# A change to a kernel

A Trainium2 kernel in raw Bass. Each change is traced through the code before it is run; then its result is given, and at the end why.

## The inputs

From the reference program:

~~~python
kernel_name = 'mk_xattn_ffn_d2_seqx_r4_4a0068'
~~~

The reference program's inputs, by name, type and shape:

~~~text
x: float32 [16, 256, 256]
ctx_1024: float32 [16, 256, 256]
mask_Bx1xSxS2_ik1: int32 [16, 1, 256, 256]
L0_xattn_W_out: float32 [256, 256]
L0_xattn_b_out: float32 [256]
L0_ffn_w1: float32 [1024, 256]
L0_ffn_b1: float32 [1024]
L0_ffn_w2: float32 [256, 1024]
L0_ffn_b2: float32 [256]
L1_xattn_Wq: float32 [256, 256]
L1_xattn_bq: float32 [256]
L1_xattn_Wk: float32 [256, 256]
L1_xattn_bk: float32 [256]
L1_xattn_Wv: float32 [256, 256]
L1_xattn_bv: float32 [256]
L1_xattn_Wo: float32 [256, 256]
L1_xattn_bo: float32 [256]
L1_ffn_Wfc_s: float32 [256, 1024]
L1_ffn_bfc_s: float32 [1024]
L1_ffn_Wproj_s: float32 [1024, 256]
L1_ffn_bproj_s: float32 [256]
L1_ffn_Wr: float32 [256, 8]
L1_ffn_Wfc: float32 [8, 256, 1024]
L1_ffn_bfc: float32 [8, 1024]
L1_ffn_Wproj: float32 [8, 1024, 256]
L1_ffn_bproj: float32 [8, 256]
~~~

## The kernel

This version passes the check below. Parts that the changes do not touch are left out, as marked.

~~~python
from contextlib import ExitStack
import concourse.bass as bass
from concourse import mybir
F32 = mybir.dt.float32
F16 = mybir.dt.float16
BF16 = mybir.dt.bfloat16
I32 = mybir.dt.int32
ALU = mybir.AluOpType
ACT = mybir.ActivationFunctionType
AX = mybir.AxisListType
P = 128
STAGE_FROM = 0
STAGE_TO = 9
def wait(eng, sem, value):
    if isinstance(value, int) and value <= 0:
        return
    eng.wait_ge(sem, value)
def wait_apart(eng, passed, sem, value):
    if isinstance(value, int):
        return wait(eng, sem, value)
    eng.wait_ge(sem, value)
    eng.sem_inc(passed, 1)
class Shape:
    def __init__(self, d):
        self.NB, self.S, self.D = d["x"].shape
        self.NQ = self.S // P
# ... lines 27 to 32 stand in the diff
                        ("rstd", [P, NT]), ("nmr", [P, NT])):
        m[name] = ctx.enter_context(nc.sbuf_tensor(name, shape, F32))
# ... lines 35 to 40 left out
def ln_vector(v, m, X, NT, D, number):
# ... lines 42 to 60 left out
    link(v.tensor_tensor(ln_a[:], ln_a[:], ln_b[:], ALU.mult))
# ... lines 62 to 68 stand in the diff
    SPLIT = 4 * DH
    UNITS = NQ * HP
    SCALE = 1.0 / D ** 0.5
    with ExitStack() as ctx:
        def sb(name, shape, dt=F32):
            return ctx.enter_context(nc.sbuf_tensor(name, shape, dt))
        def sem(name):
            return ctx.enter_context(nc.semaphore(name))
# ... lines 77 to 96 left out
        p_hi = [sb(f"p_hi{s}", [P, 2, NQ, P], F16) for s in range(4)]
        p_lo = [sb(f"p_lo{s}", [P, 2, NQ, P], F16) for s in range(4)]
# ... lines 99 to 104 stand in the diff
        s_mask = [sem(f"mask_in{s}") for s in range(2)]
# ... lines 106 to 130 left out
        s_oT = sem("oT_ready")
# ... lines 132 to 137 stand in the diff
        psum_fill = bank[6]
# ... lines 139 to 143 left out
        def at(b, u, lag):
# ... lines 145 to 149 left out
        def walk(eng, pre, tick):
            pre(0, 0)
            for b in range(2):
                for u in range(UNITS):
                    tick(b, u, b % 2)
            with eng.Fori(1, NB // 2 - 1) as i:
                for s in range(2):
                    for u in range(UNITS):
                        tick(2 * i + s, u, s)
            for b in range(NB - 2, NB):
                for u in range(UNITS):
                    tick(b, u, b % 2)
            for u in range(UNITS - 1):
                tick(NB, u, 0)
        @block.sync
        def _(sp):
            sp.dma_start(ident[:], d["ident"]).then_inc(s_const, 16)
# ... lines 167 to 170 left out
            sp.dma_start(bo_bc[:], d["L0_xattn_b_out"].rearrange("(a n) -> a n", a=1).to_broadcast([P, D])).then_inc(s_const, 16)
            def load(b, s):
                wait(sp, s_klo, b - 1)
# ... lines 174 to 184 stand in the diff
            pool.tensor_copy(ident16[:], ident[:]).then_inc(s_id16, 1)
# ... lines 186 to 188 left out
            def pre(b, s):
                b1 = b + 1
                pool.wait_ge(s_ctx[s], 8 * (b - s) + 16)
                wait_apart(pool, s_passed_p, s_PV, UNITS * (b - 1))
                pool.tensor_copy(k_split[s][:, :, :, 0, :], ctx_rows[s][:].rearrange("p t (h e) -> p t h e", h=H)).then_inc(s_khi, 1)
                pool.wait_ge(s_khi, b1)
# ... lines 195 to 200 left out
                wait_apart(pool, s_passed_p, s_fillT, 4 * (b - 1))
# ... lines 202 to 205 left out
                pool.wait_ge(s_qhi, b1)
                pool.tensor_tensor(q_split[s][:, :, :, 2, :], q_rows[s][:].rearrange("p t (h e) -> p t h e", h=H),
                                   q_split[s][:, :, :, 0, :], ALU.subtract).then_inc(s_qlo, 1)
                wait_apart(pool, s_passed_p, s_qlo, b1)
# ... lines 210 to 220 stand in the diff
            act.preload_act_table(ACT.Exp)
            def pre(b, s):
                pass
            def tick(b, u, s):
                w = at(b, u, 0)
                if w:
# ... lines 227 to 230 left out
                    for j in range(2):
                        h = 2 * (u % HP) + j
                        ins = act.activation(probs[p][:, j, :], scores[p][:, j, :], ACT.Exp, bias=neg_max[p][:, j:j + 1],
                                             scale=SCALE, accum_out=row_sum[u // HP][:, h:h + 1])
# ... lines 235 to 396 left out
def quant_mlp(nc, d, g, X, ident, banks):
    NT, D = g.NT, g.D
    FF = d["L0_ffn_w1"].shape[0]
    J = FF // P
    KC = D // P
    TPC = 4
    NC = NT // TPC
    CW = TPC * P
    with ExitStack() as ctx:
        def sb(name, shape, dt=F32):
            return ctx.enter_context(nc.sbuf_tensor(name, shape, dt))
        def sem(name):
            return ctx.enter_context(nc.semaphore(name))
        ln = g.ln
        xn = sb("xn", [P, NT, D])
# ... lines 412 to 414 left out
        w1 = sb("w1", [P, J, D])
        w2 = sb("w2", [P, KC, FF])
# ... lines 417 to 420 left out
        b1 = sb("b1", [P, J])
# ... lines 422 to 448 left out
        hf = [sb(f"hf{i}", [P, 2, CW]) for i in range(2)]
# ... lines 450 to 624 left out
        def _(v):
# ... lines 626 to 714 left out
            def output(c, i, first):
                v.wait_ge(m_y, c + 1)
                if not first:
                    v.wait_ge(m_xa, c - 1)
                v.tensor_tensor(y[i][:], banks[2][:].rearrange("p (t c) -> p t c", t=TPC),
                                scale2[:].rearrange("p (t c) -> p t c", t=1).to_broadcast([P, TPC, D]), ALU.mult).then_inc(m_ys, 1)
# ... lines 721 to 727 left out
            with v.Fori(2, NC // 2) as n:
                hidden(2 * n, 0, False)
                output(2 * n - 1, 1, False)
# ... lines 731 to 738 stand in the diff
    TOPK = 6
    BIG = 1e30
    with ExitStack() as ctx:
        def sb(name, shape, dt=F32):
            return ctx.enter_context(nc.sbuf_tensor(name, shape, dt))
        def sem(name):
            return ctx.enter_context(nc.semaphore(name))
# ... lines 746 to 780 left out
        first = sb("first", [NB, 1])
        top = sb("top", [NB, 1])
        total = sb("total", [NB, 1])
# ... lines 784 to 798 stand in the diff
# ... lines 799 to 827 left out
        def walk(eng, tick):
            for b in range(2):
                tick(b, b)
            with eng.Fori(1, NB // 2 - 1) as i:
                for s in range(2):
                    tick(2 * i + s, s)
            for b in range(NB - 2, NB + 1):
                tick(b, b % 2)
        def known(b):
            return isinstance(b, int)
        @block.sync
        def _(sp):
# ... lines 840 to 844 left out
            sp.dma_start(bo2_bc[:], d["L1_xattn_bo"].rearrange("(a n) -> a n", a=1).to_broadcast([P, D])).then_inc(c_w, 16)
# ... lines 846 to 851 left out
# ... lines 852 to 889 stand in the diff
            for q in range(4):
                for k in range(NQ):
                    n = NB // 4
                    src = bass.AP(tensor=lag_dram.tensor, offset=q * n * 2 * S + S - P - k * P, ap=[[1, P], [2 * S, n], [1, S]])
                    sp.dma_start(mixT[:, q * n:(q + 1) * n, k, :], src).then_inc(c_mx[q], 16)
# ... lines 895 to 897 left out
        def _(pool):
# ... lines 899 to 905 left out
            with pool.Fori(0, NT) as T:
# ... lines 907 to 917 stand in the diff
                if not (known(b) and b >= NB):
                    act.wait_ge(c_pr, b + 1)
                    wait(act, c_df, b - 1)
# ... lines 921 to 935 stand in the diff
        @block.tensor
        def _(pe):
# ... lines 938 to 1014 left out
        def _(v):
# ... lines 1016 to 1027 left out
            def copy_zf(b):
# ... lines 1029 to 1043 stand in the diff
                for t in range(NQ):
                    T = NQ * b + t
                    ins = v.tensor_scalar(xr[s][:, t, :], X[:, T, :], ln["rstd"][:, bass.ts(T, 1)], ln["nmr"][:, bass.ts(T, 1)],
                                          ALU.mult, ALU.add)
                ins.then_inc(c_xr, 1)
            def products(b, s):
                v.wait_ge(c_xf, b + 1)
                wait(v, c_sm, b - 1)
# ... lines 1052 to 1098 left out
            with v.Fori(0, NT // 4) as i:
                for q in range(4):
                    T = 4 * i + q
                    v.wait_ge(c_mo, T + 1)
                    v.tensor_tensor(X[:, T, :], X[:, T, :], banks[q][:, 0:D], ALU.add).then_inc(c_xa, 1)
def moe(nc, d, g, X, ident, banks, halves_dram):
    NB, S, D, NQ, NT = g.NB, g.S, g.D, g.NQ, g.NT
    NE, _, F = d["L1_ffn_Wfc"].shape
    KC, J = D // P, F // P
    SLOT = 256
    ST = SLOT // P
    PICKS = 2
    NSLOT = (PICKS * NT * P + NE * (SLOT - 1)) // SLOT
    MOST = NT * P // SLOT
# ... lines 1113 to 1118 stand in the diff
        def sem(name):
            return ctx.enter_context(nc.semaphore(name))
        slots_x = nc.dram_tensor("slots_x", [NSLOT * SLOT, D], F32).ap()
# ... lines 1122 to 1128 stand in the diff
        ones = sb("moe_ones", [P, P])
# ... lines 1130 to 1132 left out
        lT = [sb(f"lT{i}", [NE, 4 * P]) for i in range(2)]
# ... lines 1134 to 1138 left out
        base = sb("moe_base", [P, NT, NE])
        peak = [sb(f"moe_peak{i}", [P, NT]) for i in range(PICKS)]
        pick = sb("moe_pick", [P, NT])
        gate = [sb(f"gate{i}", [P, NT]) for i in range(PICKS)]
# ... lines 1143 to 1146 left out
        start = sb("start", [P, NE + 1])
# ... lines 1148 to 1173 stand in the diff
        e_p = sem("prefix_in_psum")
# ... lines 1175 to 1193 stand in the diff
        block = ctx.enter_context(nc.Block())
        def walk(eng, tick):
            for s in range(2):
                tick(s, s)
            with eng.Fori(1, NSLOT // 2) as i:
                for p in range(2):
                    tick(2 * i + p, p)
            for s in range(2 * (NSLOT // 2), NSLOT + 1):
                tick(s, s % 2)
# ... lines 1203 to 1208 stand in the diff
            sp.dma_start(before[:], d["before"]).then_inc(e_c, 16)
# ... lines 1210 to 1256 stand in the diff
            pool.wait_ge(e_set, 1)
            pool.memset(ones[:], 1.0).then_inc(e_set, 1)
            pool.wait_ge(e_pos, PICKS)
            pool.wait_ge(e_zero, 16)
            for T in range(NT):
# ... lines 1262 to 1267 stand in the diff
                for q in range(PICKS):
# ... lines 1269 to 1336 stand in the diff
            for c in range(NT // TPC):
# ... lines 1338 to 1434 stand in the diff
                ins.then_inc(e_v, 1)
# ... lines 1436 to 1441 left out
            v.wait_ge(e_lt, NT // TPC)
# ... lines 1443 to 1462 left out
            while step < NT:
# ... lines 1464 to 1466 left out
                src, step, n = dst, 2 * step, n + 1
# ... lines 1468 to 1474 left out
            v.tensor_scalar(slot_e[:], slot_ef[:], 1.0, None, ALU.subtract).then_inc(e_slot, 1)
            link(v.tensor_tensor(base[:], src[:], total[:], ALU.subtract))
            link(v.tensor_tensor(base[:].rearrange("p t e -> p (t e)"), base[:].rearrange("p t e -> p (t e)"), banks[2][:, 0:NT * NE], ALU.add))
            link(v.scalar_tensor_tensor(base[:], over(start[:, 0:NE], full, 1), float(SLOT), base[:], ALU.mult, ALU.add))
            for q in range(PICKS):
# ... lines 1480 to 1511 stand in the diff
    with ExitStack() as ctx:
# ... lines 1513 to 1515 left out
        X = ctx.enter_context(nc.sbuf_tensor("X", [P, g.NT, g.D], F32))
        ident = ctx.enter_context(nc.sbuf_tensor("ident", [P, P], F32))
        banks = [ctx.enter_context(nc.psum_tensor(f"banks{i}", [P, 1024], F32)) for i in range(4)]
# ... lines 1519 to 1527 stand in the diff
    with ExitStack() as ctx:
        s_out = ctx.enter_context(nc.semaphore("out_stored"))
        block = ctx.enter_context(nc.Block())
        @block.sync
        def _(sp):
            sp.dma_start(out.rearrange("b (t p) c -> p (b t) c", p=P), X[:]).then_inc(s_out, 16)
            sp.wait_ge(s_out, 16)
# ... lines 1535 to 1546 left out
    scale = 1.0 / (S * D)
# ... lines 1548 to 1561 left out
    SLOT = 256
# ... lines 1563 to 1586 left out
    NE, D, F = arrays["L1_ffn_Wfc"].shape
# ... lines 1588 to 1591 left out
    shape = arrays["x"].shape
# ... lines 1593 to 1596 left out
~~~

## The check

Each version is built for the chip and then run in the instruction-level simulator with its race detector on. The run must end, and the outputs must be finite and agree with the reference within bounds. A version can fail by a data race, a semaphore race, a deadlock, NaN or inf, wrong values, a read of memory that it has not written, or a refusal by the build. The simulator fills memory that was never written with NaN and refuses most reads of bytes that still belong to an earlier tile.

## Change 1, to the kernel above

~~~diff
--- before.py
+++ after.py
@@ -27,6 +27,7 @@
         self.NT = self.NB * self.NQ
 EPS = 1e-5
 LN_STEPS = 12
+WSCALE = 256.0
 def ln_memory(ctx, nc, NT):
     m = {}
     for name, shape in (("stats", [P, NT, 6]), ("ln_a", [P, NT]), ("ln_b", [P, NT]), ("ln_std", [P, NT]),
@@ -62,7 +63,7 @@
     link(v.tensor_scalar(ln_a[:], ln_a[:], -0.5, 1.5, ALU.mult, ALU.add))
     link(v.tensor_tensor(rstd[:], rstd[:], ln_a[:], ALU.mult))
     link(v.scalar_tensor_tensor(nmr[:], nmr[:], -0.5, rstd[:], ALU.mult, ALU.mult))
-def attention(nc, d, g, X, ident, banks):
+def attention(nc, d, g, X, ident, banks, halves_dram):
     NB, S, D, NQ, NT = g.NB, g.S, g.D, g.NQ, g.NT
     H, DH = 16, 16
     HP = H // 2
@@ -99,6 +100,10 @@
         o_sum = sb("o_sum", [P, H, DH])
         o_rows = [sb(f"o_rows{s}", [P, D]) for s in range(2)]
         oT = sb("oT", [P, 2, P])
+        NE, _, F = d["L1_ffn_Wfc"].shape
+        HALF = D * F // P
+        w_in = [sb(f"w_in{s}", [P, HALF]) for s in range(2)]
+        w_cut = [sb(f"w_cut{s}", [P, 2, HALF], F16) for s in range(2)]
         s_const = sem("const_in")
         s_x = sem("x_in")
         s_ctx = [sem(f"ctx_in{s}") for s in range(2)]
@@ -132,6 +137,9 @@
         s_op = sem("projected")
         s_xadd = sem("x_added")
         s_passed_v, s_passed_p = g.passed_vector, g.passed_pool
+        s_wi = [sem(f"moe_half_in{s}") for s in range(2)]
+        s_wc = sem("moe_half_cut")
+        s_ws = [sem(f"moe_half_stored{s}") for s in range(2)]
         psum_s = bank[0:2]
         psum_t = bank[2:4]
         psum_o = bank[4:6]
@@ -174,11 +182,35 @@
                 sp.dma_start(ctx_rows[s][:], ctx_view[:, b, :, :]).then_inc(s_ctx[s], 16)
                 wait(sp, s_mb, b - 1)
                 sp.dma_start(mask_int[s][:], mask_view[:, b, :, :]).then_inc(s_mask[s], 16)
+            def load_half(e, s):
+                wait(sp, s_wc, 3 * (2 * e + s - 1))
+                if isinstance(e, int) and e == NE:
+                    src = (d["L1_ffn_Wfc_s"].rearrange("(k p) f -> p k f", p=P) if s == 0 else
+                           d["L1_ffn_Wproj_s"].rearrange("(j p) c -> p j c", p=P))
+                else:
+                    src = (d["L1_ffn_Wfc"][bass.ds(e, 1)].rearrange("o (k p) f -> p (o k) f", p=P) if s == 0 else
+                           d["L1_ffn_Wproj"][bass.ds(e, 1)].rearrange("o (j p) c -> p (o j) c", p=P))
+                sp.dma_start(w_in[s][:].rearrange("p (k f) -> p k f", k=src.shape[1]), src).then_inc(s_wi[s], 16)
+            def store_half(e, s):
+                sp.wait_ge(s_wc, 3 * (2 * e + s + 1))
+                sp.dma_start(halves_dram[bass.ds(2 * e + s, 1)].rearrange("o p n -> p (o n)"),
+                             w_cut[s][:].rearrange("p a n -> p (a n)")).then_inc(s_ws[s], 16)
             for b in range(2):
                 load(b, b)
+                load_half(0, b)
             with sp.Fori(1, NB // 2) as i:
                 for s in range(2):
                     load(2 * i + s, s)
+                    load_half(i, s)
+                    store_half(i - 1, s)
+            for e in range(NB // 2, NE + 1):
+                for s in range(2):
+                    load_half(e, s)
+                    store_half(e - 1, s)
+            for s in range(2):
+                store_half(NE, s)
+            for s in range(2):
+                sp.wait_ge(s_ws[s], 16 * (NE + 1))
         @block.gpsimd
         def _(pool):
             pool.wait_ge(s_const, 48)
@@ -210,11 +242,23 @@
                 for t in range(NQ):
                     ins = pool.tensor_copy(q_split[s][:, t, :, 1:4:2, :], q_split[s][:, t, :, 0:3:2, :])
                 ins.then_inc(s_qdup, 1)
+            def cut(n, s):
+                wait_apart(pool, s_passed_p, s_wi[s], 8 * (n - s) + 16)
+                wait_apart(pool, s_passed_p, s_ws[s], 8 * (n - s))
+                pool.tensor_scalar(w_in[s][:], w_in[s][:], WSCALE, None, ALU.mult).then_inc(s_wc, 1)
+                wait_apart(pool, s_passed_p, s_wc, 3 * n + 1)
+                pool.tensor_copy(w_cut[s][:, 0, :], w_in[s][:]).then_inc(s_wc, 1)
+                pool.wait_ge(s_wc, 3 * n + 2)
+                pool.tensor_tensor(w_cut[s][:, 1, :], w_in[s][:], w_cut[s][:, 0, :], ALU.subtract).then_inc(s_wc, 1)
             for b in range(2):
                 pre(b, b)
+                cut(b, b)
             with pool.Fori(1, NB // 2) as i:
                 for s in range(2):
                     pre(2 * i + s, s)
+                    cut(2 * i + s, s)
+            for n in range(NB, 2 * (NE + 1)):
+                cut(n, n % 2)
         @block.scalar
         def _(act):
             ln_scalar(act, ln, NT, 0)
@@ -731,8 +775,7 @@
                 hidden(2 * n + 1, 1, False)
                 output(2 * n, 0, False)
             output(NC - 1, 1, False)
-WSCALE = 256.0
-def autocorrelation(nc, d, g, X, ident, banks, halves_dram):
+def autocorrelation(nc, d, g, X, ident, banks):
     NB, S, D, NQ, NT = g.NB, g.S, g.D, g.NQ, g.NT
     KC = D // P
     DZ = D + 1
@@ -784,15 +827,6 @@
         lag_w = sb("lag_w", [NB, 2, S])
         lag_e = sb("lag_e", [NB, S])
         mixT = sb("mixT", [P, NB, NQ, S])
-        NE, _, F = d["L1_ffn_Wfc"].shape
-        HALF = KC * F
-        place = mixT[:].rearrange("p b q s -> p (b q s)")
-        w_in = [place[:, s * HALF:(s + 1) * HALF] for s in range(2)]
-        w_cut = [place[:, (2 + s) * HALF:(3 + s) * HALF].bitcast(F16).rearrange("p (a n) -> p a n", a=2) for s in range(2)]
-        c_wi = [sem(f"moe_weights_in{s}") for s in range(2)]
-        c_wh = sem("weights_high")
-        c_wl = sem("weights_low")
-        c_wst = [sem(f"weights_stored{s}") for s in range(2)]
         lag_dram = nc.dram_tensor("lag_weights", [NB, 2 * S], F32).ap()
         c_w = sem("c_weights_in")
         c_ctx = [sem(f"c_ctx_in{s}") for s in range(2)]
@@ -852,38 +886,11 @@
             def load(b, s):
                 wait(sp, c_tr, b - 1)
                 sp.dma_start(ctx_in[s][:], rows[:, b, :, :]).then_inc(c_ctx[s], 16)
-            def load_weights(i, s):
-                wait(sp, c_wl, 2 * i + s - 1)
-                if known(i) and i == NE:
-                    src = (d["L1_ffn_Wfc_s"].rearrange("(k p) f -> p k f", p=P) if s == 0 else
-                           d["L1_ffn_Wproj_s"].rearrange("(j p) c -> p j c", p=P))
-                else:
-                    src = (d["L1_ffn_Wfc"][bass.ds(i, 1)].rearrange("o (k p) f -> p (o k) f", p=P) if s == 0 else
-                           d["L1_ffn_Wproj"][bass.ds(i, 1)].rearrange("o (j p) c -> p (o j) c", p=P))
-                sp.dma_start(w_in[s].rearrange("p (k f) -> p k f", k=src.shape[1]), src).then_inc(c_wi[s], 16)
-            def store_weights(i, s):
-                sp.wait_ge(c_wl, 2 * i + s + 1)
-                sp.dma_start(halves_dram[bass.ds(2 * i + s, 1)].rearrange("o p n -> p (o n)"),
-                             w_cut[s].rearrange("p a n -> p (a n)")).then_inc(c_wst[s], 16)
-            for s in range(2):
-                load(s, s)
-                load_weights(0, s)
-            for s in range(2):
-                load(2 + s, s)
-                load_weights(1, s)
-                store_weights(0, s)
-            with sp.Fori(2, NB // 2) as i:
+            for b in range(2):
+                load(b, b)
+            with sp.Fori(1, NB // 2) as i:
                 for s in range(2):
                     load(2 * i + s, s)
-                    load_weights(i, s)
-                    store_weights(i - 1, s)
-            for s in range(2):
-                load_weights(NE, s)
-                store_weights(NE - 1, s)
-            for s in range(2):
-                store_weights(NE, s)
-            for s in range(2):
-                sp.wait_ge(c_wst[s], 16 * (NE + 1))
             sp.wait_ge(c_lw, 2)
             sp.dma_start(lag_dram, lag_w[:].rearrange("b a s -> b (a s)")).then_inc(c_ls, 16)
             sp.wait_ge(c_ls, 16)
@@ -907,11 +914,6 @@
                 pool.tensor_tensor(X[:, T, :], X[:, T, :], bias_bc[:], ALU.add).then_inc(c_xb, 1)
         @block.scalar
         def _(act):
-            def high(n, s):
-                act.wait_ge(c_wi[s], 8 * (n - s) + 16)
-                if not (known(n) and n < 2):
-                    act.wait_ge(c_wst[s], 8 * (n - s))
-                act.activation(w_cut[s][:, 0, :], w_in[s], ACT.Copy, scale=WSCALE).then_inc(c_wh, 1)
             def tick(b, s):
                 if not (known(b) and b + 1 >= NB):
                     columns(b + 1, 1 - s)
@@ -921,15 +923,12 @@
                     act.activation(z[s][:], banks[1][:].rearrange("p (t c) -> p t c", t=NQ)[:, :, 0:DZ], ACT.Copy).then_inc(c_z, 1)
                     act.activation(vp[:, bass.ts(b, NQ), :], banks[2][:].rearrange("p (t c) -> p t c", t=NQ)[:, :, 0:D],
                                    ACT.Copy).then_inc(c_vp, 1)
-                    high(b, s)
             def columns(b, s):
                 act.wait_ge(c_tr, b + 1)
                 wait(act, c_pr, b - 1)
                 act.activation(ctxT[s][:].rearrange("p k t -> p (k t)"), banks[0][:, s * 512:(s + 1) * 512], ACT.Copy).then_inc(c_cT, 1)
             columns(0, 0)
             walk(act, tick)
-            for s in range(2):
-                high(2 * NE + s, s)
             ln_scalar(act, ln, NT, 2)
             act.wait_ge(c_tp, 1)
             act.activation(lag_e[:], work[:], ACT.Exp, bias=top[:, 0:1], scale=1.0, accum_out=total[:]).then_inc(c_ex, 1)
@@ -1029,15 +1028,8 @@
                 v.wait_ge(c_df, b + 1)
                 v.tensor_tensor(zf[:, b, :, :], banks[3][:].rearrange("p (t c) -> p t c", t=NQ)[:, :, 0:DZ], zf_bias[:], ALU.add)\
                  .then_inc(c_zf, 1)
-            def low(n, s):
-                v.wait_ge(c_wh, n + 1)
-                v.scalar_tensor_tensor(w_cut[s][:, 1, :], w_in[s], WSCALE, w_cut[s][:, 0, :], ALU.mult, ALU.subtract).then_inc(c_wl, 1)
-            with v.Fori(0, NB // 2) as i:
-                for s in range(2):
-                    copy_zf(2 * i + s)
-                    low(2 * i + s, s)
-            for s in range(2):
-                low(2 * NE + s, s)
+            with v.Fori(0, NB) as b:
+                copy_zf(b)
             ln_vector(v, ln, X, NT, D, 2)
             def normalised(b, s):
                 wait(v, c_xf, b - 1)
@@ -1113,6 +1105,8 @@
     TPC = 4
     CHUNKS = NT // ST
     RING = 8
+    EARLY = CHUNKS // 2
+    LATE = CHUNKS - EARLY
     with ExitStack() as ctx:
         def sb(name, shape, dt=F32):
             return ctx.enter_context(nc.sbuf_tensor(name, shape, dt))
@@ -1122,7 +1116,8 @@
         slots_y = nc.dram_tensor("slots_y", [NSLOT * SLOT, D], F32).ap()
         ln = g.ln
         xn = sb("moe_xn", [P, NT, D])
-        xnT = sb("moe_xnT", [P, KC, NT * P])
+        xT32 = [sb(f"moe_xT32_{i}", [P, KC, 4 * P]) for i in range(2)]
+        xnT = sb("moe_xnT", [P, 2, KC, NT * P], F16)
         zeros = sb("zeros", [P, D])
         wr = sb("wr", [P, KC, NE])
         before = sb("before", [P, P])
@@ -1148,26 +1143,28 @@
         cmp_s = sb("cmp_s", [P, NSLOT, NE])
         slot_ef = sb("slot_ef", [P, NSLOT])
         slot_e = sb("slot_e", [P, NSLOT], I32)
-        w1 = [sb(f"moe_w1_{i}", [P, KC, F]) for i in range(2)]
-        w2 = [sb(f"moe_w2_{i}", [P, J, D]) for i in range(2)]
+        w1 = [sb(f"moe_w1_{i}", [P, 2, KC, F], F16) for i in range(2)]
+        w2 = [sb(f"moe_w2_{i}", [P, 2, J, D], F16) for i in range(2)]
         b1 = [sb(f"moe_b1_{i}", [P, J]) for i in range(2)]
         b2 = [sb(f"moe_b2_{i}", [P, D]) for i in range(2)]
         rows = [sb(f"moe_rows{i}", [P, ST, D]) for i in range(2)]
-        rT = [sb(f"moe_rT{i}", [P, KC, SLOT]) for i in range(2)]
-        hT = [sb(f"moe_hT{i}", [P, J, SLOT]) for i in range(2)]
+        rT = [sb(f"moe_rT{i}", [P, 2, KC, SLOT], F16) for i in range(2)]
+        hf = [sb(f"moe_hf{i}", [P, J, SLOT]) for i in range(2)]
+        hT = [sb(f"moe_hT{i}", [P, 2, J, SLOT], F16) for i in range(2)]
         y = [sb(f"moe_y{i}", [P, ST, D]) for i in range(2)]
-        ring = [sb(f"moe_ring{i}", [P, D]) for i in range(RING)]
+        ring = [xn[:, i, :] for i in range(RING)]
         e_c = sem("moe_constants_in")
         e_set = sem("moe_constants_set")
         e_zero = sem("slots_zeroed")
         e_v = sem("moe_vector_step")
         e_xn = sem("moe_xn_ready")
         e_t = sem("moe_xn_transposed")
-        e_tc = sem("moe_xnT_copied")
+        e_tc = sem("moe_xT32_copied")
+        e_xh = sem("moe_xnT_high")
+        e_xl = sem("moe_xnT_low")
         e_l = sem("logits_in_psum")
         e_lc = sem("logits_copied")
         e_lt = sem("logits_transposed")
-        e_lr = sem("logits_ready")
         e_d = sem("gate_difference")
         e_e = sem("gate_exp_ready")
         e_m = sem("picks_ready")
@@ -1175,19 +1172,19 @@
         e_pos = sem("positions_ready")
         e_slot = sem("slot_experts_ready")
         e_sc = sem("rows_scattered")
-        e_w = [sem(f"moe_weights_in{i}") for i in range(2)]
+        e_w1 = [sem(f"moe_w1_in{i}") for i in range(2)]
+        e_w2 = [sem(f"moe_w2_in{i}") for i in range(2)]
         e_r = [sem(f"moe_rows_in{i}") for i in range(2)]
         e_rt = sem("rows_transposed")
-        e_rc = sem("rows_copied")
+        e_rh = sem("rT_high")
+        e_rl = sem("rT_low")
         e_f = sem("moe_hidden_in_psum")
         e_g = sem("moe_gelu_done")
+        e_hh = sem("moe_hidden_high")
+        e_hl = sem("moe_hidden_low")
         e_o = sem("moe_output_in_psum")
-        e_y = sem("moe_y_ready")
+        e_y = sem("moe_output_taken")
         e_st = [sem(f"moe_y_stored{i}") for i in range(2)]
-        e_f2 = sem("shared_hidden_in_psum")
-        e_g2 = sem("shared_gelu_done")
-        e_o2 = sem("shared_output_in_psum")
-        e_y2 = sem("shared_added")
         e_ga = [sem(f"rows_gathered{i}") for i in range(RING)]
         e_ad = sem("gathered_added")
         e_b = sem("shared_bias_added")
@@ -1203,6 +1200,10 @@
         def known(s):
             return isinstance(s, int)
         SHARED = NSLOT % 2
+        assert SHARED == 1 and EARLY % 2 == 0 and LATE % 2 == 0
+        def weights_loaded(s, p):
+            return 32 * (1 + p) + 16 * (s - p)
+        OUT = [banks[2][:, p * 512:(p + 1) * 512] for p in range(2)]
         @block.sync
         def _(sp):
             sp.dma_start(wr[:], d["L1_ffn_Wr"].rearrange("(k p) e -> p k e", p=P)).then_inc(e_c, 16)
@@ -1210,47 +1211,67 @@
             sp.dma_start(e_rank[:], d["e_rank"]).then_inc(e_c, 16)
             sp.dma_start(e_table[:], d["e_table"]).then_inc(e_c, 16)
             sp.dma_start(s_table[:], d["s_table"]).then_inc(e_c, 16)
+            def shared1():
+                sp.dma_start(w1[SHARED][:].rearrange("p a k f -> p (a k f)"), halves_dram[2 * NE]).then_inc(e_w1[SHARED], 16)
+                sp.dma_start(b1[SHARED][:], d["moe_b1s"]).then_inc(e_w1[SHARED], 16)
+            def shared2():
+                sp.dma_start(w2[SHARED][:].rearrange("p a j c -> p (a j c)"), halves_dram[2 * NE + 1]).then_inc(e_w2[SHARED], 16)
+                sp.dma_start(b2[SHARED][:], d["L1_ffn_bproj_s"].rearrange("(a n) -> a n", a=1).to_broadcast([P, D])).then_inc(e_w2[SHARED], 16)
+            shared1()
+            shared2()
             sp.wait_ge(e_set, 1)
             n = NSLOT * SLOT // P
             sp.dma_start(slots_x.rearrange("(p n) c -> p n c", p=P), zeros[:].rearrange("p (n c) -> p n c", n=1).to_broadcast([P, n, D]))\
               .then_inc(e_zero, 16)
-            def weights(s, p):
-                wait(sp, e_y, s - 1)
-                sp.wait_ge(e_slot, 1)
-                e = sp.value_load(slot_e[0:1, bass.ts(s, 1)], min_val=0, max_val=NE - 1)
-                sp.dma_start(w1[p][:], d["L1_ffn_Wfc"][bass.ds(e, 1)].rearrange("o (k p) f -> p (o k) f", p=P)).then_inc(e_w[p], 16)
-                sp.dma_start(w2[p][:], d["L1_ffn_Wproj"][bass.ds(e, 1)].rearrange("o (j p) c -> p (o j) c", p=P)).then_inc(e_w[p], 16)
-                sp.dma_start(b1[p][:], d["moe_b1"][bass.ds(e, 1)].rearrange("o p j -> p (o j)")).then_inc(e_w[p], 16)
-                sp.dma_start(b2[p][:], d["L1_ffn_bproj"][bass.ds(e, 1)].to_broadcast([P, D])).then_inc(e_w[p], 16)
+            def expert(s):
+                return sp.value_load(slot_e[0:1, bass.ts(s, 1)], min_val=0, max_val=NE - 1)
+            def first_weights(s, p):
+                e = expert(s)
+                wait(sp, e_g, 4 * (EARLY + s - 1) if not (known(s) and s == 0) else 0)
+                sp.dma_start(w1[p][:].rearrange("p a k f -> p (a k f)"), halves_dram[bass.ds(2 * e, 1)].rearrange("o p n -> p (o n)")).then_inc(e_w1[p], 16)
+                sp.dma_start(b1[p][:], d["moe_b1"][bass.ds(e, 1)].rearrange("o p j -> p (o j)")).then_inc(e_w1[p], 16)
+            def second_weights(s, p):
+                e = expert(s)
+                wait(sp, e_y, EARLY + s - 1 if not (known(s) and s == 0) else 0)
+                sp.dma_start(w2[p][:].rearrange("p a j c -> p (a j c)"), halves_dram[bass.ds(2 * e + 1, 1)].rearrange("o p n -> p (o n)")).then_inc(e_w2[p], 16)
+                sp.dma_start(b2[p][:], d["L1_ffn_bproj"][bass.ds(e, 1)].to_broadcast([P, D])).then_inc(e_w2[p], 16)
             def slot_rows(s, p):
                 wait(sp, e_rt, s - 1)
                 sp.dma_start(rows[p][:], slots_x[bass.ts(s, SLOT), :].rearrange("(t p) c -> p t c", p=P)).then_inc(e_r[p], 16)
             def store(s, p):
-                sp.wait_ge(e_y, s + 1)
+                sp.wait_ge(e_y, EARLY + s + 1)
                 sp.dma_start(slots_y[bass.ts(s, SLOT), :].rearrange("(t p) c -> p t c", p=P), y[p][:]).then_inc(e_st[p], 16)
-            weights(0, 0)
-            weights(1, 1)
+            sp.wait_ge(e_slot, 1)
+            first_weights(0, 0)
+            second_weights(0, 0)
             sp.wait_ge(e_sc, 16 * PICKS * NT)
             slot_rows(0, 0)
             slot_rows(1, 1)
+            sp.wait_ge(e_g, 4 * EARLY)
+            first_weights(1, 1)
+            sp.wait_ge(e_y, EARLY)
+            second_weights(1, 1)
             def tick(s, p):
                 if not (known(s) and s + 2 >= NSLOT):
                     slot_rows(s + 2, p)
-                    weights(s + 2, p)
-                store(s, p)
+                    first_weights(s + 2, p)
+                if known(s) and s + 2 == NSLOT:
+                    sp.wait_ge(e_g, 4 * (EARLY + NSLOT - 1))
+                    shared1()
+                if not (known(s) and s < 1):
+                    store(s - 1, 1 - p)
+                    if not (known(s) and s + 1 >= NSLOT):
+                        second_weights(s + 1, 1 - p)
+                    if known(s) and s + 1 == NSLOT:
+                        sp.wait_ge(e_y, EARLY + NSLOT - 1)
+                        shared2()
             for s in range(2):
                 tick(s, s)
             with sp.Fori(1, NSLOT // 2 - 1) as i:
                 for p in range(2):
                     tick(2 * i + p, p)
-            for s in range(2 * (NSLOT // 2 - 1), NSLOT):
+            for s in range(2 * (NSLOT // 2 - 1), NSLOT + 1):
                 tick(s, s % 2)
-                if s == NSLOT - 2:
-                    wait(sp, e_y, NSLOT - 1)
-                    sp.dma_start(w1[SHARED][:], d["L1_ffn_Wfc_s"].rearrange("(k p) f -> p k f", p=P)).then_inc(e_w[SHARED], 16)
-                    sp.dma_start(w2[SHARED][:], d["L1_ffn_Wproj_s"].rearrange("(j p) c -> p j c", p=P)).then_inc(e_w[SHARED], 16)
-                    sp.dma_start(b1[SHARED][:], d["moe_b1s"]).then_inc(e_w[SHARED], 16)
-                    sp.dma_start(b2[SHARED][:], d["L1_ffn_bproj_s"].rearrange("(a n) -> a n", a=1).to_broadcast([P, D])).then_inc(e_w[SHARED], 16)
         @block.gpsimd
         def _(pool):
             pool.memset(zeros[:], 0.0).then_inc(e_set, 1)
@@ -1262,6 +1283,7 @@
                 for q in range(PICKS):
                     pool.indirect_dma_start(out=slots_x, out_offset=bass.IndirectOffsetOnAxis(ap=pos[q][:, T:T + 1], axis=0),
                                             in_=xn[:, T, :], in_offset=None).then_inc(e_sc, 16)
+            pool.wait_ge(e_sc, 16 * PICKS * NT)
             for p in range(2):
                 pool.wait_ge(e_st[p], 16 * ((NSLOT + 1 - p) // 2))
             for T in range(NT):
@@ -1269,68 +1291,78 @@
                     n = PICKS * T + q
                     if n >= RING:
                         pool.wait_ge(e_ad, n - RING + 1)
-                    pool.indirect_dma_start(out=ring[n % RING][:], out_offset=None, in_=slots_y,
+                    pool.indirect_dma_start(out=ring[n % RING], out_offset=None, in_=slots_y,
                                             in_offset=bass.IndirectOffsetOnAxis(ap=pos[q][:, T:T + 1], axis=0))\
                         .then_inc(e_ga[n % RING], 16)
+        def copy_logits(act, c):
+            act.wait_ge(e_l, c + 1)
+            if c >= 2:
+                act.wait_ge(e_lt, c - 1)
+            act.activation(lT[c % 2][:], banks[2][0:NE, (c % 2) * 512:(c % 2) * 512 + 512], ACT.Copy).then_inc(e_lc, 1)
         @block.scalar
         def _(act):
             ln_scalar(act, ln, NT, 3)
             act.preload_act_table(ACT.Copy)
             for c in range(NT // TPC):
                 act.wait_ge(e_t, c + 1)
-                act.activation(xnT[:, :, c * TPC * P:(c + 1) * TPC * P], banks[c % 2][:].rearrange("p (k t) -> p k t", k=KC), ACT.Copy).then_inc(e_tc, 1)
-            for c in range(NT // TPC):
-                act.wait_ge(e_l, c + 1)
                 if c >= 2:
-                    act.wait_ge(e_lt, c - 1)
-                act.activation(lT[c % 2][:], banks[2][0:NE, (c % 2) * 512:(c % 2) * 512 + 512], ACT.Copy).then_inc(e_lc, 1)
+                    act.wait_ge(e_l, c - 1)
+                src = banks[c % 2][:].rearrange("p (k t) -> p k t", k=KC)
+                act.activation(xT32[c % 2][:], src, ACT.Copy).then_inc(e_tc, 1)
+                act.activation(xnT[:, 0, :, c * TPC * P:(c + 1) * TPC * P], src, ACT.Copy).then_inc(e_xh, 1)
+                if c >= 1:
+                    copy_logits(act, c - 1)
+            copy_logits(act, NT // TPC - 1)
             act.wait_ge(e_d, 1)
             act.activation(gate[1][:], peak[1][:], ACT.Exp).then_inc(e_e, 1)
             act.preload_act_table(ACT.Gelu_apprx_tanh)
             def copy_rows(s, p):
                 act.wait_ge(e_rt, s + 1)
-                wait(act, e_f, 4 * (s - 1))
-                act.activation(rT[p][:].rearrange("p k t -> p (k t)"), banks[3][:, 512:1024], ACT.Copy).then_inc(e_rc, 1)
-            def gelu(s, p):
+                if not (known(s) and s < 2):
+                    act.wait_ge(e_f, 4 * (EARLY + s - 1))
+                act.activation(rT[p][:, 0, :, :].rearrange("p k t -> p (k t)"), banks[3][:, 512:1024], ACT.Copy).then_inc(e_rh, 1)
+            def gelu(n, p, buffer):
                 for jp in range(J // 2):
-                    act.wait_ge(e_f, 4 * s + jp + 1)
+                    act.wait_ge(e_f, 4 * n + jp + 1)
                     if jp == 0:
-                        wait(act, e_o, s - 1)
+                        wait(act, e_hl, 4 * (n - 1))
                     for q in range(2):
                         j = 2 * jp + q
                         src = banks[jp // 2][:, (jp % 2) * 512 + q * SLOT:(jp % 2) * 512 + (q + 1) * SLOT]
-                        ins = act.activation(hT[p][:, j, :], src, ACT.Gelu_apprx_tanh, bias=b1[p][:, j:j + 1])
+                        ins = act.activation(hf[p][:, j, :], src, ACT.Gelu_apprx_tanh, bias=b1[buffer][:, j:j + 1], scale=1.0 / WSCALE)
                     ins.then_inc(e_g, 1)
+            def shared_gelus(base, count):
+                for c in range(2):
+                    gelu(base + c, (base + c) % 2, SHARED)
+                with act.Fori(1, count // 2) as i:
+                    for p in range(2):
+                        gelu(base + 2 * i + p, (base + p) % 2, SHARED)
             def tick(s, p):
                 if not (known(s) and s + 1 >= NSLOT):
                     copy_rows(s + 1, 1 - p)
                 if not (known(s) and s >= NSLOT):
-                    gelu(s, p)
+                    gelu(EARLY + s, p, p)
+            act.wait_ge(e_w1[SHARED], 32)
+            shared_gelus(0, EARLY)
             copy_rows(0, 0)
             walk(act, tick)
-            def shared_gelu(c, p):
-                for jp in range(J // 2):
-                    act.wait_ge(e_f2, 4 * c + jp + 1)
-                    if jp == 0:
-                        wait(act, e_o2, c - 1)
-                    for q in range(2):
-                        j = 2 * jp + q
-                        src = banks[jp // 2][:, (jp % 2) * 512 + q * SLOT:(jp % 2) * 512 + (q + 1) * SLOT]
-                        ins = act.activation(hT[p][:, j, :], src, ACT.Gelu_apprx_tanh, bias=b1[SHARED][:, j:j + 1])
-                    ins.then_inc(e_g2, 1)
-            act.wait_ge(e_w[SHARED], 64 * ((NSLOT + 1 - SHARED) // 2) + 64)
-            act.wait_ge(e_o, NSLOT)
-            for c in range(2):
-                shared_gelu(c, c)
-            with act.Fori(1, CHUNKS // 2) as i:
-                for p in range(2):
-                    shared_gelu(2 * i + p, p)
+            act.wait_ge(e_w1[SHARED], weights_loaded(NSLOT, SHARED))
+            shared_gelus(EARLY + NSLOT, LATE)
+        def chunk_logits(pe, c):
+            pe.wait_ge(e_tc, c + 1)
+            if c >= 2:
+                pe.wait_ge(e_lc, c - 1)
+            for k in range(KC):
+                ins = pe.matmul(banks[2][0:NE, (c % 2) * 512:(c % 2) * 512 + 512], wr[:, k, :], xT32[c % 2][:, k, :],
+                                start=(k == 0), stop=(k == KC - 1))
+            ins.then_inc(e_l, 1)
         def turn(pe, c):
             pe.wait_ge(e_lc, c + 1)
             for t in range(TPC):
                 T = TPC * c + t
                 ins = pe.transpose(banks[3][:, T * NE:(T + 1) * NE], lT[c % 2][:, t * P:(t + 1) * P], ident[0:NE, 0:NE])
             ins.then_inc(e_lt, 1)
+        PARTS = ((0, 0), (0, 1), (1, 0))
         @block.tensor
         def _(pe):
             pe.wait_ge(e_c, 16 * 5)
@@ -1338,97 +1370,95 @@
                 pe.wait_ge(e_xn, TPC * (c + 1))
                 if c >= 2:
                     pe.wait_ge(e_tc, c - 1)
+                    pe.wait_ge(e_xh, c - 1)
+                    pe.wait_ge(e_xl, c - 1)
                 for k in range(KC):
                     for t in range(TPC):
                         ins = pe.transpose(banks[c % 2][:, k * 512 + t * P:k * 512 + (t + 1) * P], xn[:, TPC * c + t, k * P:(k + 1) * P], ident[:])
                 ins.then_inc(e_t, 1)
-            for c in range(NT // TPC):
-                pe.wait_ge(e_tc, c + 1)
-                if c >= 2:
-                    pe.wait_ge(e_lc, c - 1)
-                for k in range(KC):
-                    ins = pe.matmul(banks[2][0:NE, (c % 2) * 512:(c % 2) * 512 + 512], wr[:, k, :], xnT[:, k, c * 512:(c + 1) * 512],
-                                    start=(k == 0), stop=(k == KC - 1))
-                ins.then_inc(e_l, 1)
                 if c:
-                    turn(pe, c - 1)
+                    chunk_logits(pe, c - 1)
+                if c > 1:
+                    turn(pe, c - 2)
+            chunk_logits(pe, NT // TPC - 1)
+            turn(pe, NT // TPC - 2)
             turn(pe, NT // TPC - 1)
             pe.wait_ge(e_m, 1)
             pe.wait_ge(e_set, 2)
             pe.matmul(banks[2][:, 0:NT * NE], before[:], tmp[:].rearrange("p t e -> p (t e)"), start=True, stop=True)
             pe.matmul(banks[2][:, 512:512 + NT * NE], ones[:], tmp[:].rearrange("p t e -> p (t e)"), start=True, stop=True).then_inc(e_p, 1)
             pe.wait_ge(e_pos, PICKS)
+            pe.wait_ge(e_xh, NT // TPC)
+            pe.wait_ge(e_xl, NT // TPC)
             def rows_T(s, p):
                 pe.wait_ge(e_r[p], 8 * (s - p) + 16)
-                wait(pe, e_rc, s)
+                wait(pe, e_rl, s)
                 for k in range(KC):
                     for t in range(ST):
                         ins = pe.transpose(banks[3][:, 512 + (k * ST + t) * P:512 + (k * ST + t + 1) * P], rows[p][:, t, k * P:(k + 1) * P], ident[:])
                 ins.then_inc(e_rt, 1)
-            def first(s, p):
-                pe.wait_ge(e_w[p], 32 * (s - p) + 64)
-                pe.wait_ge(e_rc, s + 1)
+            def first(n, buffer, moving):
                 for jp in range(J // 2):
-                    wait(pe, e_g, 4 * (s - 1) + jp + 1)
+                    wait(pe, e_g, 4 * (n - 1) + jp + 1)
                     for q in range(2):
                         j = 2 * jp + q
                         at = (jp % 2) * 512 + q * SLOT
                         for k in range(KC):
-                            ins = pe.matmul(banks[jp // 2][:, at:at + SLOT], w1[p][:, k, j * P:(j + 1) * P], rT[p][:, k, :],
-                                            start=(k == 0), stop=(k == KC - 1))
+                            for w, x in PARTS:
+                                ins = pe.matmul(banks[jp // 2][:, at:at + SLOT], w1[buffer][:, w, k, j * P:(j + 1) * P], moving(x, k),
+                                                start=(k == 0 and (w, x) == PARTS[0]), stop=(k == KC - 1 and (w, x) == PARTS[-1]))
                     ins.then_inc(e_f, 1)
-            def second(s, p):
-                pe.wait_ge(e_g, 4 * s + 4)
-                wait(pe, e_y, s)
+            def second(n, p, buffer):
+                pe.wait_ge(e_hl, 4 * n + 4)
+                wait(pe, e_y, n - 1)
                 for t in range(ST):
                     for j in range(J):
-                        ins = pe.matmul(banks[3][:, t * D:(t + 1) * D], hT[p][:, j, t * P:(t + 1) * P], w2[p][:, j, :],
-                                        start=(j == 0), stop=(j == J - 1))
+                        for w, x in PARTS:
+                            ins = pe.matmul(OUT[p][:, t * D:(t + 1) * D], hT[p][:, x, j, t * P:(t + 1) * P], w2[buffer][:, w, j, :],
+                                            start=(j == 0 and (w, x) == PARTS[0]), stop=(j == J - 1 and (w, x) == PARTS[-1]))
                 ins.then_inc(e_o, 1)
+            def shared_chunks(base, chunk0, count):
+                def one(c):
+                    first(base + c, SHARED, lambda x, k: xnT[:, x, k, bass.ts(c + chunk0, SLOT)])
+                q = base % 2
+                one(0)
+                one(1)
+                second(base, q, SHARED)
+                with pe.Fori(1, count // 2) as i:
+                    one(2 * i)
+                    second(base + 2 * i - 1, 1 - q, SHARED)
+                    one(2 * i + 1)
+                    second(base + 2 * i, q, SHARED)
+                second(base + count - 1, 1 - q, SHARED)
+            pe.wait_ge(e_w1[SHARED], 32)
+            pe.wait_ge(e_w2[SHARED], 32)
+            shared_chunks(0, 0, EARLY)
             def tick(s, p):
                 if not (known(s) and s + 1 >= NSLOT):
                     rows_T(s + 1, 1 - p)
                 if not (known(s) and s >= NSLOT):
-                    first(s, p)
+                    pe.wait_ge(e_w1[p], weights_loaded(s, p))
+                    pe.wait_ge(e_rl, s + 1)
+                    first(EARLY + s, p, lambda x, k: rT[p][:, x, k, :])
                 if not (known(s) and s < 1):
-                    second(s - 1, 1 - p)
+                    pe.wait_ge(e_w2[1 - p], weights_loaded(s - 1, 1 - p))
+                    second(EARLY + s - 1, 1 - p, 1 - p)
             rows_T(0, 0)
             walk(pe, tick)
-            def shared_first(c, p):
-                for jp in range(J // 2):
-                    wait(pe, e_g2, 4 * (c - 1) + jp + 1)
-                    for q in range(2):
-                        j = 2 * jp + q
-                        at = (jp % 2) * 512 + q * SLOT
-                        for k in range(KC):
-                            ins = pe.matmul(banks[jp // 2][:, at:at + SLOT], w1[SHARED][:, k, j * P:(j + 1) * P],
-                                            xnT[:, k, bass.ts(c, SLOT)], start=(k == 0), stop=(k == KC - 1))
-                    ins.then_inc(e_f2, 1)
-            def shared_second(c, p):
-                pe.wait_ge(e_g2, 4 * c + 4)
-                wait(pe, e_y2, c)
-                for t in range(ST):
-                    for j in range(J):
-                        ins = pe.matmul(banks[3][:, t * D:(t + 1) * D], hT[p][:, j, t * P:(t + 1) * P], w2[SHARED][:, j, :],
-                                        start=(j == 0), stop=(j == J - 1))
-                ins.then_inc(e_o2, 1)
-            pe.wait_ge(e_w[SHARED], 64 * ((NSLOT + 1 - SHARED) // 2) + 64)
-            pe.wait_ge(e_y, NSLOT)
-            shared_first(0, 0)
-            shared_first(1, 1)
-            shared_second(0, 0)
-            with pe.Fori(1, CHUNKS // 2) as i:
-                shared_first(2 * i, 0)
-                shared_second(2 * i - 1, 1)
-                shared_first(2 * i + 1, 1)
-                shared_second(2 * i, 0)
-            shared_second(CHUNKS - 1, 1)
+            pe.wait_ge(e_w1[SHARED], weights_loaded(NSLOT, SHARED))
+            pe.wait_ge(e_w2[SHARED], weights_loaded(NSLOT, SHARED))
+            shared_chunks(EARLY + NSLOT, EARLY, LATE)
         @block.vector
         def _(v):
             ln_vector(v, ln, X, NT, D, 3)
             with v.Fori(0, NT) as T:
                 v.tensor_scalar(xn[:, T, :], X[:, T, :], ln["rstd"][:, bass.ts(T, 1)], ln["nmr"][:, bass.ts(T, 1)],
                                 ALU.mult, ALU.add).then_inc(e_xn, 1)
+            for c in range(NT // TPC):
+                at = slice(c * TPC * P, (c + 1) * TPC * P)
+                v.wait_ge(e_xh, c + 1)
+                v.tensor_tensor(xnT[:, 1, :, at], banks[c % 2][:].rearrange("p (k t) -> p k t", k=KC), xnT[:, 0, :, at], ALU.subtract)\
+                 .then_inc(e_xl, 1)
             done = 0
             def link(ins):
                 nonlocal done
@@ -1480,32 +1510,66 @@
                 link(v.tensor_tensor(hot[q][:], hot[q][:], base[:], ALU.mult))
                 link(v.tensor_reduce(posf[q][:], hot[q][:], AX.X, ALU.add))
                 v.tensor_copy(pos[q][:], posf[q][:]).then_inc(e_pos, 1)
+            def low_rows(s, p):
+                v.wait_ge(e_rh, s + 1)
+                v.tensor_tensor(rT[p][:, 1, :, :].rearrange("p k t -> p (k t)"), banks[3][:, 512:1024],
+                                rT[p][:, 0, :, :].rearrange("p k t -> p (k t)"), ALU.subtract).then_inc(e_rl, 1)
+            def cut(n, p):
+                for jp in range(J // 2):
+                    at = slice(2 * jp, 2 * jp + 2)
+                    v.wait_ge(e_g, 4 * n + jp + 1)
+                    if jp == 0:
+                        wait(v, e_o, n - 1)
+                    v.tensor_copy(hT[p][:, 0, at, :], hf[p][:, at, :]).then_inc(e_hh, 1)
+                    v.wait_ge(e_hh, 4 * n + jp + 1)
+                    v.tensor_tensor(hT[p][:, 1, at, :], hf[p][:, at, :], hT[p][:, 0, at, :], ALU.subtract).then_inc(e_hl, 1)
             def output(s, p):
-                v.wait_ge(e_o, s + 1)
+                v.wait_ge(e_o, EARLY + s + 1)
                 if not (known(s) and s < 2):
                     v.wait_ge(e_st[p], 8 * (s - p))
-                v.wait_ge(e_w[p], 32 * (s - p) + 64)
-                v.tensor_tensor(y[p][:], banks[3][:, 0:ST * D].rearrange("p (t c) -> p t c", t=ST),
-                                b2[p][:].rearrange("p c -> p () c").to_broadcast([P, ST, D]), ALU.add).then_inc(e_y, 1)
-            for s in range(2):
-                output(s, s)
-            with v.Fori(1, NSLOT // 2) as i:
-                for p in range(2):
-                    output(2 * i + p, p)
-            output(NSLOT - 1, (NSLOT - 1) % 2)
-            v.wait_ge(e_w[SHARED], 64 * ((NSLOT + 1 - SHARED) // 2) + 64)
-            for c in range(CHUNKS):
-                v.wait_ge(e_o2, c + 1)
-                at = slice(ST * c, ST * (c + 1))
-                v.tensor_tensor(X[:, at, :], X[:, at, :], banks[3][:, 0:ST * D].rearrange("p (t c) -> p t c", t=ST), ALU.add).then_inc(e_y2, 1)
-                v.wait_ge(e_y2, c + 1)
+                v.wait_ge(e_w2[p], weights_loaded(s, p))
+                v.scalar_tensor_tensor(y[p][:], OUT[p].rearrange("p (t c) -> p t c", t=ST), 1.0 / WSCALE,
+                                       b2[p][:].rearrange("p c -> p () c").to_broadcast([P, ST, D]), ALU.mult, ALU.add).then_inc(e_y, 1)
+            def shared_output(n, p, chunk):
+                at = bass.ts(chunk, ST)
+                v.wait_ge(e_o, n + 1)
+                v.scalar_tensor_tensor(X[:, at, :], OUT[p].rearrange("p (t c) -> p t c", t=ST), 1.0 / WSCALE, X[:, at, :], ALU.mult, ALU.add)\
+                 .then_inc(e_y, 1)
+                v.wait_ge(e_y, n + 1)
                 v.tensor_tensor(X[:, at, :], X[:, at, :], b2[SHARED][:].rearrange("p c -> p () c").to_broadcast([P, ST, D]), ALU.add).then_inc(e_b, 1)
-                v.wait_ge(e_b, c + 1)
-                for T in range(ST * c, ST * (c + 1)):
+            v.wait_ge(e_w2[SHARED], 32)
+            cut(0, 0)
+            cut(1, 1)
+            shared_output(0, 0, 0)
+            with v.Fori(1, EARLY // 2) as i:
+                cut(2 * i, 0)
+                shared_output(2 * i - 1, 1, 2 * i - 1)
+                cut(2 * i + 1, 1)
+                shared_output(2 * i, 0, 2 * i)
+            shared_output(EARLY - 1, 1, EARLY - 1)
+            v.wait_ge(e_b, EARLY)
+            def tick(s, p):
+                if not (known(s) and s + 1 >= NSLOT):
+                    low_rows(s + 1, 1 - p)
+                if not (known(s) and s >= NSLOT):
+                    cut(EARLY + s, p)
+                if not (known(s) and s < 1):
+                    output(s - 1, 1 - p)
+            low_rows(0, 0)
+            walk(v, tick)
+            v.wait_ge(e_w2[SHARED], weights_loaded(NSLOT, SHARED))
+            late = EARLY + NSLOT
+            cut(late, late % 2)
+            for c in range(LATE):
+                if c + 1 < LATE:
+                    cut(late + c + 1, (late + c + 1) % 2)
+                shared_output(late + c, (late + c) % 2, EARLY + c)
+                v.wait_ge(e_b, EARLY + c + 1)
+                for T in range(NT * c // LATE, NT * (c + 1) // LATE):
                     for q in range(PICKS):
                         n = PICKS * T + q
                         v.wait_ge(e_ga[n % RING], 16 * (n // RING + 1))
-                        v.scalar_tensor_tensor(X[:, T, :], ring[n % RING][:], gate[q][:, T:T + 1], X[:, T, :], ALU.mult, ALU.add).then_inc(e_ad, 1)
+                        v.scalar_tensor_tensor(X[:, T, :], ring[n % RING], gate[q][:, T:T + 1], X[:, T, :], ALU.mult, ALU.add).then_inc(e_ad, 1)
                         v.wait_ge(e_ad, n + 1)
 def program(nc, d, out):
     g = Shape(d)
@@ -1519,9 +1583,9 @@
         NE, _, F = d["L1_ffn_Wfc"].shape
         halves_dram = nc.dram_tensor("moe_halves", [2 * (NE + 1), P, 2 * g.D * F // P], F16).ap()
         if STAGE_FROM == 0:
-            attention(nc, d, g, X, ident, banks)
+            attention(nc, d, g, X, ident, banks, halves_dram)
             quant_mlp(nc, d, g, X, ident, banks)
-            autocorrelation(nc, d, g, X, ident, banks, halves_dram)
+            autocorrelation(nc, d, g, X, ident, banks)
             moe(nc, d, g, X, ident, banks, halves_dram)
         store(nc, out, g, X)
 def store(nc, out, g, X):
~~~

### Trace

1. The diff, hunk by hunk.
- `WSCALE` moves to the top of the file.
- Attention gains `w_in`, `w_cut`, semaphores `s_wi`, `s_wc`, `s_ws`, SP functions `load_half` and `store_half`, and Pool function `cut`.
- Autocorrelation loses the same work (`high`, `low`, `load_weights`, `store_weights`) and its alias on `mixT`. `copy_zf` loops over `NB`.
- `moe` gains `EARLY`, `LATE`, `xT32`, an fp16 two-part `xnT`, fp16 `w1`, `w2`, `rT`, `hT`, and `hf`. `ring` becomes slices of `xn`. `e_w` splits into `e_w1` and `e_w2`; `e_lr` and the second-phase semaphores go.
- `moe` SP: the shared weights load first, then experts, then shared again. Pool waits for `e_sc`. ACT, PE and Vector get early chunks, experts and late chunks, with outputs in `OUT`, the two halves of `banks[2]`.
- `program` passes `halves_dram` to attention.

2. Sizes. The layouts fit NQ=2, D=256 and J=8 (four pairs per `4 * n`). The old weight loop gives NE = NB//2. With NB=16 and NT=32, NSLOT = (8192+2040)//256 = 39, so SHARED=1, CHUNKS=16 and EARLY=LATE=8; the assert holds. These values are inferred. Which slot the shared weights take in the refills checked below depends only on SHARED=1, which the assert itself requires.

3. Space. Attention grows by 2×8 KiB for `w_in` and 2×8 KiB for `w_cut`. `moe` grows by 8 (`xT32`) + 16 (`hf`) − 8 (`ring`) = 16 KiB. Both totals include declarations that are left out, so neither can be formed.

4. Does `load_half` overwrite a live half? Half n waits for `s_wc` 3(n-1), which is all three ops of half n-2. `store_half` n waits for 3(n+1). `cut` n waits for `s_wi[s]` ≥ 8(n-s)+16: 16 at n=0, 64 at n=6, 144 at n=16, where nine loads have been made. It also waits for `s_ws[s]` ≥ 8(n-s), the store of n-2. Inside `cut`, `3 * n + 1` and `3 * n + 2` separate the dependent Pool ops. SP ends on `16 * (NE + 1)` per slot, so every half is in DRAM before `moe` reads it.

5. Can attention lock up? SP issues load b, half b, then store b-2. Pool does `pre(b)`, then `cut(b)`. Half b needs cut b-2, and cut b-2 needs store b-4, which SP issued two ticks earlier. The chain always points backwards.

6. Layout and operands. Half 2e is Wfc in (k f) order and 2e+1 is Wproj in (j c) order, matching `w1` "p a k f" and `w2` "p a j c". 2·256·1024/128 = 4096 elements fills a DRAM row. Pool touches only SBUF. Weights carry a factor of 256, and `scale=1.0 / WSCALE` with an unscaled bias suits `func(scale * in + bias)`. Outputs are multiplied by 1/256 before `b2` is added.

7. Autocorrelation. The removed waits are on `c_wi`, `c_wst`, `c_wh` and `c_wl`, all belonging to removed buffers. `copy_zf(b)` still waits for `c_df` b+1. Whether a left-out line names `e_lr` or a removed autocorrelation name cannot be seen.

8. Transposes. ACT reads `banks[c % 2]` twice and raises `e_xh`; Vector reads the bank only after that, so the two readers do not collide. PE rewrites it after `e_tc`, `e_xh` and `e_xl` ≥ c-1. `xT32[c % 2]` is rewritten after `e_l` c-1. At PE c=3, `turn(1)` needs `e_lc` 2, supplied by ACT at c=2 from `e_l` 2. ACT c=3 copies logits 2 and needs `e_lt` 1, already raised. The tail calls logits 7, turn 6, turn 7. No cycle.

9. Hidden pipeline. `first(n)` waits per pair on `e_g` of n-1, and each pair owns one 2 KiB bank. `gelu(n)` waits for `e_hl` 4(n-1), freeing `hf` of n-2. `cut(n)` waits for `e_o` n-1, freeing `hT` of n-2. `second(n)` waits for `e_y` n-1, freeing `OUT` of n-2. Parities hold: late base 47 starts at q=1, and Vector uses `(late + c) % 2`.

10. Load counts. `weights_loaded` gives 32 at s=0, 64 at s=1, 64 at s=2. At s=39, p=1 it gives 64+608=672: 32 early, 19 experts at 32, 32 late. It matches.

11. Is each refill of slot 1 ordered after its last reader? For `w1[1]` and `b1[1]`, SP waits for `e_g` 32, raised by gelu 7 after its matmuls. That covers both. For `w2[1]`, `e_y` 8 follows `e_o` 8, so the matmuls have finished reading.

12. For `b2[1]`, the early reader is inside `shared_output`. Its first instruction is the `scalar_tensor_tensor` on `X` and `OUT[p]` with `.then_inc(e_y, 1)`. Next come `v.wait_ge(e_y, n + 1)` and `v.tensor_tensor(X[:, at, :], X[:, at, :], b2[SHARED][:]...` with `.then_inc(e_b, 1)`. So `e_y` counts an instruction before the read of `b2[SHARED]`.

13. The counts at the hand-over: outputs 0 to 7 raise `e_y` once each. It becomes 8 when the first instruction of `shared_output(7, ...)` ends. Vector then starts the bias add that reads `b2[1]`. SP, at `sp.wait_ge(e_y, EARLY)`, is released by that same increment and runs `second_weights(1, 1)`; its inner wait is again 8+1-1 = 8. That function issues `sp.dma_start(b2[p][:], d["L1_ffn_bproj"]...` with p=1, which writes the very tile being read.

14. Does another edge order them? `e_b` 8 is awaited only by Vector, in `v.wait_ge(e_b, EARLY)`. SP's preceding waits are `e_slot`, `e_sc`, `e_rt`, `e_g` 32 and `e_y` 8, none raised after the bias add. The `w2` DMA issued just before is not a wait, and no semaphore ties its completion to the next DMA. The Trainium skill's DMA page makes a semaphore wait on the issuing sequencer the means of ordering a DMA. Nothing orders read and write.

15. The reload after the experts: `shared2()` waits for `e_y` 8+38 = 46, raised by expert 37's single output instruction, which itself reads `b2[1]`. That one is ordered. The fault lies only at the early-to-expert hand-over.

16. SP tail: tick 37 waits for `e_g` 184 (expert 37), then calls `shared1`. Tick 38 stores 37 and calls `shared2`; tick 39 stores 38. PE, ACT and Vector walk 0 to 39. No lock is found.

17. `ring` over `xn`: the transposes precede `e_pos`, and the added `pool.wait_ge(e_sc, 16 * PICKS * NT)` ends the scatters' reads before any gather writes. Late gathers add four tiles per chunk; tiles 30 and 31 at c=7 follow `e_b` 16.

18. Ranking. The unordered write to `b2[1]` exists on every schedule, because `e_y` 8 precedes the bias add by construction. Out-of-space remains a lesser unknown. The forecast is a data race on `moe_b2_1` between SP's load and Vector's last early bias add.

Verdict before the run: it fails with a data race (chance of passing: 9 in 100).

### Result

The version failed with a data race.

~~~text
RaceCondition: Single-core race (core 0)
WRITE(moe_b2_1) without proper synchronization with prior op READ(moe_b2_1) which is DVE instruction #2559, but this WRITE is only synchronized with DVE instructions through #2558. The current op is SDMA packets on HWDGE queue of SP (qSPDynamicHW) engines 0,1,2,3,4,5,6,7,8,9,10,11,12,13,14,15 (#136 on engine 0).
Prior Instruction I-9866 : DVE TensorTensor wait:S[moe_output_taken]>=8 out=[dt.float32@X_set+3584:[[8192, 128], [1, 512]]] in=[dt.float32@X_set+3584:[[8192, 128], [1, 512]], dt.float32@moe_b2_1_set:[[256, 128], [0, 2], [1, 256]]] op=AluOpType.add  update:S[shared_bias_added]++1
Current Instruction I-6653 :  SP DMACopy out=[dt.float32@moe_b2_1_set:[[256, 128], [1, 256]], R64[SP_bcreg0_lo:SP_bcreg0_hi]] in=[dt.float32@in_L1_ffn_bproj_set:R[SP_tmp_6651][[0, 128], [1, 256]], R64[SP_bcreg0_lo:SP_bcreg0_hi]] queue=qSPDynamicHW mode=Copy oob_is_err=True cce_op=AluOpType.bypass single_packet=False ant_dge_precooked=True  update:S[moe_w2_in1]+=16
~~~

## Trying a fix

Steps 12 to 14 found it: `e_y` 8 (`moe_output_taken`) covers SP's write of `moe_b2_1` only through DVE #2558, while the bias add is #2559. The repair must wait for `e_b` (`shared_bias_added`) at EARLY; the later reloads follow expert outputs, whose one instruction reads `b2`.

~~~diff
--- before.py
+++ after.py
@@ -1250,5 +1250,5 @@
             sp.wait_ge(e_g, 4 * EARLY)
             first_weights(1, 1)
-            sp.wait_ge(e_y, EARLY)
+            sp.wait_ge(e_b, EARLY)
             second_weights(1, 1)
             def tick(s, p):
~~~

Every early bias add raises `e_b`, so 8 covers the last read of `b2[1]`, and it also implies `e_y` 8. No lock is added: that add needs nothing further from SP. Increment 9 comes only after the late weights, which SP loads after this wait, so the count is safe. Later experts and late chunks have not been proved by the failed run; a second fault or a bound on values there is the remaining risk. Chance of passing: 85 in 100.

The patched version passed the check.

The pass confirms that the bias adds' own count orders the slot 1 reload, and that no second fault or wrong value followed; the patched version was not run on a chip. The patch cures the fault. It also makes the `w2` load in `second_weights(1, 1)` wait for the last early bias add, though `e_y` 8 had freed `w2[1]`. No other reload in the printed code has this fault.

## Why change 1 failed

The rule is that a buffer last read by one engine's compute may be reloaded by a DMA that another engine issues only after a wait on an increment that is ordered after that read. The Trainium skill's DMA page adds that DMA engines do not wait on semaphores, so any semaphore wait for them happens on the issuing sequencer. A chip has the same open window and could add the bias of slot 1's expert to chunk 7; not run.

Before the change the shared chunks came last and `b2[SHARED]` was not reloaded after them.

The trace in hindsight. The forecast was right, by the real cause. Steps 12 and 13 decided it.

Step 14 is false in "SP's preceding waits are `e_slot`, `e_sc`, `e_rt`, `e_g` 32 and `e_y` 8". `slot_rows(0, 0)` and `slot_rows(1, 1)` pass -1 and 0 to `wait`, which returns without waiting, so no `e_rt` wait precedes; one on `e_set` 1 does. The conclusion stands.

Step 2 inferred its sizes. The message confirms two: X rows of 8192 elements give NT = 32 at D = 256, and the wait for 8 matches EARLY. The space doubt of steps 3 and 18 and the left-out names of step 7 are settled by the patched version's pass.

To carry over. When a change adds a reload of a buffer after a use, check that the reload waits for an increment that is ordered after the buffer's last read, especially where one stage is two instructions and the first of them raises the count.
